# A change to a kernel

A Trainium2 kernel in raw Bass. Each change is traced through the code before it is run; then its result is given, and at the end why.

## The inputs

From the reference program:

~~~python
kernel_name = 'mk_recurrent_d2_jaxref_r8_8e7c6c'
~~~

The reference program's inputs, by name, type and shape:

~~~text
L0_attn_x: float32 [1, 2048, 128]
L0_attn_Wq: float32 [128, 128]
L0_attn_bq: float32 [128]
L0_attn_Wk: float32 [128, 128]
L0_attn_bk: float32 [128]
L0_attn_Wv: float32 [128, 128]
L0_attn_bv: float32 [128]
L0_ffn_Wqkv: float32 [384, 128]
L0_ffn_bqkv: float32 [384]
L0_ffn_Wo: float32 [128, 128]
L0_ffn_bo: float32 [128]
L0_ffn_g1: float32 [128]
L0_ffn_be1: float32 [128]
L0_ffn_g2: float32 [128]
L0_ffn_be2: float32 [128]
L0_ffn_Wg: float32 [8, 128]
L0_ffn_W1: float32 [8, 128, 512]
L0_ffn_b1: float32 [8, 512]
L0_ffn_W2: float32 [8, 512, 128]
L0_ffn_b2: float32 [8, 128]
L1_attn_W_qkv: float32 [128, 384]
L1_attn_W_out: float32 [128, 128]
L1_ffn_g1: float32 [128]
L1_ffn_g2: float32 [128]
L1_ffn_Wq: float32 [128, 128]
L1_ffn_Wkc: float32 [32, 128]
L1_ffn_Wvc: float32 [32, 128]
L1_ffn_Wo: float32 [128, 128]
L1_ffn_Wr: float32 [8, 128]
L1_ffn_expert_bias: float32 [8]
L1_ffn_sW1: float32 [128, 128]
L1_ffn_sW2: float32 [128, 128]
L1_ffn_sW3: float32 [128, 128]
L1_ffn_eW1: float32 [8, 128, 128]
L1_ffn_eW2: float32 [8, 128, 128]
L1_ffn_eW3: float32 [8, 128, 128]
~~~

## The kernel

This version passes the check below. Parts that the changes do not touch are left out, as marked.

~~~python
import math
from contextlib import ExitStack
import concourse.bass as bass
from concourse import mybir
P = 128
T = 2048
NT = T // P
D = 128
F32 = mybir.dt.float32
F32R = mybir.dt.float32r
BF16 = mybir.dt.bfloat16
I32 = mybir.dt.int32
# ... lines 13 to 24 left out
NC = T // CS
# ... lines 26 to 34 left out
DM = D // HM
SCM = float(DM) ** -0.5
R_ROWS = 3 * DM
M_ROWS = R_ROWS + 2
# ... lines 39 to 71 left out
EARLY = 9
TG = 4
NG = NT // TG
class Region:
    def __init__(self, tensor, size):
        self.tensor, self.size, self.at = tensor, size, 0
    def reset(self, at=0):
        self.at = at
    def take(self, *shape):
        words = 1
        for d in shape:
            words *= d
        assert self.at + words <= self.size, (self.at, words, self.size)
        a = self.tensor[:, self.at:self.at + words]
        self.at += words
        names = "abcd"[:len(shape)]
        if len(shape) == 1:
            return a
        return a.rearrange(f"p ({' '.join(names)}) -> p {' '.join(names)}", **dict(zip(names, shape)))
# ... lines 91 to 101 left out
def at(a, i):
# ... lines 103 to 106 left out
    return one.rearrange(f"p o {names} -> p (o {names.split()[0]}) {' '.join(names.split()[1:])}")
def over_tiles(tile):
    for i in range(NT):
        tile(i, i % 2, first=i == 0, more=i + 1 < NT)
# ... lines 111 to 123 left out
def cuts(sizes):
    at, found = 0, []
    for n in sizes:
        found.append((at, at + n))
        at += n
    return found
def bass_recurrent_two_layers(nc, A, out):
    with ExitStack() as ctx:
# ... lines 132 to 138 left out
        chunk_sums = nc.dram_tensor("chunk_sums", [NC, 2 * D], F32, kind="Internal").ap()
        region = Region(sb("region", [P, REGION]), REGION)
# ... lines 141 to 160 left out
        before = sb("before", [P, P])
# ... lines 162 to 170 left out
        mv = sb("mv", [P, NT, 2])
        vare = sb("vare", [P, NT])
        mhalf = sb("mhalf", [P, NT])
        rstd = sb("rstd", [P, NT])
# ... lines 175 to 179 left out
        upto = sb("upto", [P, E0, NT])
        scanmask = sb("scanmask", [P, E0, NT])
        cnt_i = sb("cnt_i", [P, E0], I32)
        pad = sb("pad", [P, E0])
        end = sb("end", [P, E0])
        base = sb("base", [P, E0])
        slot_f = sb("slot_f", [P, NT])
        slot = sb("slot", [P, NT], U32)
        wstart = sb("wstart", [P, WINDOWS, E0])
        wcmp = sb("wcmp", [P, WINDOWS, E0])
        wexp_f = sb("wexp_f", [P, WINDOWS])
        wexp = sb("wexp", [P, WINDOWS], I32)
        xg = region.take(GROUP, D)
        overlay = region.at
        prob = region.take(2, T)
        probT = region.take(2, 512)
        rmax = sb("rmax", [P, 2, 4])
        nmax = sb("nmax", [P, NT])
        rsum = sb("rsum", [P, NT, 2])
        bq_col = sb("bq_col", [P, 1])
        rinv = sb("rinv", [P, NT])
        region.reset(overlay)
        xgT = region.take(GROUP, P)
# ... lines 203 to 210 stand in the diff
        wq1, wk1, wv1, wout1, wmq, wmo, wr = (wl1[:, a:b] for a, b in cuts([D, D, D, D, D + 2 * DM, D, E1]))
        e13 = sb("e13", [P, ES, 2 * D])
        e2 = sb("e2", [P, ES, D])
        g1_cols = sb("g1_cols", [P, 2])
        rg1_col, rg2_col = g1_cols[:, 0:1], g1_cols[:, 1:2]
        eb_row = sb("eb_row", [P, E1])
        msq = sb("msq", [P, NT])
        rstdq = sb("rstdq", [P, NT])
        shift = sb("shift", [P, NT])
        each_group = [slice(TG * g, TG * (g + 1)) for g in range(NG)]
        region.reset()
        sm = region.take(2, H1, CS)
        p1T = region.take(H1 // 2, P)
        q1T = region.take(T)
        qk = region.take(2, 512)
        region.reset(8192)
        vz = region.take(2, 4 * GC, VZ)
        k4 = region.take(2, GC, HG, CS)
        xsum = region.take(NC)
        xcum = region.take(NC)
        cums = region.take(2, NC)
        mx1 = region.take(2, H1)
        rden = region.take(2 * P)
        kraw = region.take(512)
        region.reset(16384)
        qkv = region.take(NT, D + 2 * DM)
        ka = region.take(NT, M_ROWS)
        crossT = region.take(T)
        qtile2 = region.take(2, HM, M_ROWS)
        o1T = y[:, :, :].rearrange("p t d -> p (t d)")
        region.reset()
# ... lines 242 to 248 left out
        region.reset(6144)
# ... lines 250 to 256 left out
        region.reset(4352)
# ... lines 258 to 269 left out
        region.reset(6144)
# ... lines 271 to 279 left out
        s_x = [sem(f"s_x{g}") for g in range(NG)]
        s_w0 = sem("s_w0"); s_rows0 = sem("s_rows0"); s_wexp = sem("s_wexp")
        s_const = sem("s_const"); s_zero = sem("s_zero"); s_zeroed = sem("s_zeroed")
        dve_step = sem("dve_step"); pool_step = sem("pool_step"); act_step = sem("act_step")
        var_ready = [sem(f"var{n}_ready") for n in range(5)]
        rstd_ready = [sem(f"rstd{n}_ready") for n in range(5)]
# ... lines 286 to 295 left out
        gathered = [sem(f"gathered{g}") for g in range(NG)]
        s_out = sem("s_out"); fin_ready = sem("fin_ready")
        s_w1 = sem("s_w1")
        zn_ready = sem("zn_ready"); z_ready = sem("z_ready"); zs_ready = sem("zs_ready"); xn0_ready = sem("xn0_ready"); g_ready = sem("g_ready"); x1_ready = sem("x1_ready")
# ... lines 300 to 308 left out
        nx_ready = sem("nx_ready"); wmq_ready = sem("wmq_ready"); rstdq_ready = sem("rstdq_ready"); q_high_ready = sem("q_high_ready"); q_low_ready = sem("q_low_ready")
# ... lines 310 to 318 left out
        def window_experts(engine, i):
            _, e = nc.values_load_multi_w_load_instructions(
                wexp[0:1, bass.ds(i * GROUP, GROUP)], engines=(engine,), min_val=0, max_val=E0 - 1,
                skip_runtime_bounds_check_because="wexp is a count of experts, and taken to at most E0 - 1")
            return e
        small = NT // 2
        scores_of = lambda i: ps[:, 4 + (2 * (i % 2) if i < small else 0):8, :].rearrange("p b c -> p (b c)")[:, 0:(i + 1) * P]
        banks_of = lambda i: i // 4 + 1
        scores_before = lambda i: sum(banks_of(n) for n in range(i))
        probs_before = lambda i: i + max(0, i - small)
        prob_flat = prob.rearrange("p a b -> p (a b)")
        prob_of = lambda i: prob_flat[:, i % 4 * (T // 2):][:, 0:(i + 1) * P] if i < small else prob[:, i % 2, 0:(i + 1) * P]
        def bank(n):
            return ps[:, n, :]
        small = NT // 2
        early_order = [("mha", 0), ("mha", 1), ("mha", 2), ("norm", 0), ("mha", 3), ("project", 0), ("norm", 1), ("norm", 2), ("norm", 3)]
        early_order += [("turn_y", g) for g in range(NG)]
        early_order += [("scores", 0), ("scores", 1), ("logits", 0), ("values", 0), ("scores", 2), ("values", 1), ("ranks", 0)]
        for i in range(2, EARLY):
            if i + 1 < EARLY:
                early_order.append(("scores", i + 1))
            early_order.append(("values", i))
        after = {EARLY + 1: [("added", 0), ("added", 1)],
                 EARLY + 2: [("added", 2), ("added", 3)],
# ... lines 343 to 349 stand in the diff
            if i + 2 < NT:
                late_order.append(("scores", i + 2))
            late_order += after.get(i, [])
        attention_fill = {stage: NG + n for n, stage in enumerate(
            b for b in early_order + late_order if b[0] in ("values", "mha", "turn_y", "logits", "ranks"))}
        D_FILLS = dict(zip(
# ... lines 356 to 362 stand in the diff
                  9: [("kaT", 1), ("qkv", 6), ("product", 0), ("product", 1)],
                  10: [("v1", 3), ("qkv", 7)], 11: [("kaT", 2), ("cross", 0), ("product", 2), ("split", 3)],
                  12: [("kaT", 3), ("cross", 1), ("product", 3), ("weighted", 0), ("query_tile", 0), ("query_tile", 1)],
                  13: [("cross", 2), ("query", 0), ("weighted", 1), ("added1", 0)],
                  14: [("cross", 3), ("query", 1), ("weighted", 2), ("added1", 1)], 15: [("weighted", 3), ("added1", 2)]}
        chunk_order = []
        for i in range(NT + 2):
# ... lines 370 to 383 stand in the diff
                chunk_order.append(("chunk_turn", i - 1))
            chunk_order += more[2:]
            if i >= NT - 1:
                chunk_order += [("max0", u) for u in FIRST_MAXIMA[i - NT + 1]]
        chunk_order.append(("chunk_out", NT - 1))
        drains = dict(turn1=1, k1=1, q1=1, v1=2, qkv=1, kaT=1, cum=1, cross=1, query=1)
        fills = [("turn1", 0), ("q1", 0), ("v1", 0)] + [b for b in chunk_order if b[0] in drains]
        fill_of = {b: n for n, b in enumerate(fills)}
        drained_before, drained_by = {}, {}
        for n, b in enumerate(fills):
            drained_before[b] = drained_by[fills[n - 1]] if n else 0
            drained_by[b] = drained_before[b] + drains[b[0]]
        tokens = lambda g: slice(512 * g, 512 * (g + 1))
        fill_bank = lambda stage, g: {"turn1": 4, "k1": 5, "q1": 6, "v1": 7}[stage] if g == 0 and stage in ("turn1", "k1", "q1", "v1") else 1
        slot_of = lambda m: 4 * (m // 2 % 2) + 2 * (m // 4) + m % 2
        rows = lambda r, n: r.unsqueeze(1).broadcast_to([P, n, D])
        block = ctx.enter_context(nc.Block())
        @block.sync
        def _(sp):
            for g, r in enumerate(each_group):
                sp.dma_start(x[:, r, :], A["x"].rearrange("(t p) d -> p t d", p=P)[:, r, :]).then_inc(s_x[g], 16)
            sp.dma_start(w0[:, :], A["w0"]).then_inc(s_w0, 16)
            sp.dma_start(cols0[:, :], A["cols0"]).then_inc(s_w0, 16)
# ... lines 407 to 443 left out
        def _(pool):
# ... lines 445 to 450 left out
            link(pool.memset(mhalf[:, :], -0.5))
# ... lines 452 to 464 left out
            def inverse_deviation(n, g, eps):
                r = each_group[g]
                pool.wait_ge(var_ready[n], TG * (g + 1))
                link(pool.tensor_scalar(vare[:, r], mv[:, r, 1], eps, None, ALU.add))
                if n < 1:
                    pool.tensor_tensor(rstd[:, r], vare[:, r], mhalf[:, r], ALU.pow).then_inc(rstd_ready[n], 1)
                else:
                    link(pool.tensor_tensor(rstd[:, r], vare[:, r], mhalf[:, r], ALU.pow))
                    link(pool.tensor_tensor(shift[:, r], mv[:, r, 0], rstd[:, r], ALU.mult))
                    pool.tensor_scalar(shift[:, r], shift[:, r], -1.0, None, ALU.mult).then_inc(rstd_ready[n], 1)
            def inverse_root(n, g, eps):
                r = each_group[g]
                pool.wait_ge(var_ready[n], TG * (g + 1))
                link(pool.tensor_tensor(msq[:, r], mv[:, r, 0], mv[:, r, 0], ALU.mult))
                link(pool.tensor_tensor(msq[:, r], msq[:, r], mv[:, r, 1], ALU.add))
                link(pool.tensor_scalar(vare[:, r], msq[:, r], eps, None, ALU.add))
                pool.tensor_tensor(rstd[:, r], vare[:, r], mhalf[:, r], ALU.pow).then_inc(rstd_ready[n], 1)
            for g in range(NG):
                inverse_deviation(0, g, 1e-5)
            pool.wait_ge(s_w0, 48)
            pool.tensor_scalar(bq_col[:, :], cols0[:, 2:3], float(D) ** -0.5, None, ALU.mult).then_inc(bq_ready, 1)
# ... lines 486 to 489 left out
            for g in range(NG):
                inverse_deviation(1, g, 1e-5)
# ... lines 492 to 526 left out
                for t in range(TG * g, TG * (g + 1)):
                    pool.indirect_dma_start(out=moe[:, t, :], out_offset=None, in_=slots_out[:, :],
                                            in_offset=bass.IndirectOffsetOnAxis(ap=slot[:, t:t + 1], axis=0)).then_inc(gathered[g], 16)
            for g in range(NG):
                gather(g)
            pool.wait_ge(s_w1, 80)
            pool.tensor_scalar(wmq, wmq, rg1_col, None, ALU.mult).then_inc(wmq_ready, 1)
            pool.memset(vz[:, :, :, :], 0.0).then_inc(zeros_ready, 1)
            for g in range(NG):
                inverse_deviation(2, g, 1e-5)
            def rows_weighted(g):
                r = each_group[g]
                pool.wait_ge(z_ready, g + 1)
                pool.wait_ge(d_drained, attention_fill["values", TG * g + TG - 1] + 1)
                pool.tensor_tensor(s0[:, r, :], s0[:, r, :], moe[:, r, :], ALU.mult).then_inc(zs_ready, 1)
            def normalised(g):
                pool.wait_ge(rstd_ready[3], g + 1)
                for t in range(TG * g, TG * (g + 1)):
                    pool.tensor_scalar(xn[:, t, :], x[:, t, :], rstd[:, t:t + 1], shift[:, t:t + 1], ALU.mult, ALU.add).then_inc(xn0_ready, 1)
            rows_weighted(0)
            rows_weighted(1)
            inverse_deviation(3, 0, 1e-5)
            normalised(0)
            rows_weighted(2)
# ... lines 551 to 564 stand in the diff
                    pool.wait_ge(s_done, TG * (g - 1))
                for h in range(HG):
                    ins = pool.tensor_scalar(k4[:, g % 2, :, h, :], kraw[:, :].rearrange("p (c s) -> p c s", s=CS), mask4[:, h:h + 1],
                                             None, ALU.mult)
                ins.then_inc(k4_ready, 1)
            def split_keys(g):
                r = each_group[g]
                kv = qkv[:, r, D:D + DM]
                pool.wait_ge(high_ready, g + 1)
                pool.tensor_copy(ka[:, r, 2 * DM:3 * DM], ka[:, r, 0:DM]).then_inc(ka_ready, 1)
                pool.tensor_tensor(ka[:, r, DM:2 * DM].bitcast(F32R), kv, ka[:, r, 0:DM], ALU.subtract).then_inc(ka_ready, 1)
            def cross_product(g):
                pool.wait_ge(f_drained, max(drained_by["cum", 0], drained_by["q1", g]))
                if g >= 2:
                    pool.wait_ge(f_filled, fill_of["cross", g - 2] + 1)
                pool.tensor_tensor(qk[:, g % 2, :].rearrange("p (c s) -> p c s", s=CS),
                                   q1T[:, tokens(g)].rearrange("p (c s) -> p c s", s=CS),
                                   cums[:, 0, GC * g:GC * (g + 1)].unsqueeze(2).broadcast_to([P, GC, CS]), ALU.mult).then_inc(qk_ready, 1)
            def expert_halves(e):
                pool.wait_ge(eh_ready, e + 1)
                pool.tensor_tensor(el[e], e13[:, e, :], eh[e].bitcast(F32), ALU.subtract).then_inc(el_ready, 1)
            def cross_added(g):
                pool.wait_ge(cv_ready, 2 * g + 2)
                pool.wait_ge(n_ready, 2 * g + 2)
                pool.tensor_tensor(o1T[:, tokens(g)], o1T[:, tokens(g)], crossT[:, tokens(g)], ALU.add).then_inc(o1_ready, 1)
            def cross_weighted(g):
                pool.wait_ge(f_drained, drained_by["cross", g])
                c_ = crossT[:, tokens(g)].rearrange("p (c s) -> p c s", s=CS)
                v_ = cums[:, 1, GC * g:GC * (g + 1)].unsqueeze(2).broadcast_to([P, GC, CS])
# ... lines 594 to 600 stand in the diff
            def whole_sum(i, p, first):
                tiles = PIECES[p]
                o = sp[:, p % SUM_RING, :]
                held = lambda t: pm[:, t // 2 % HELD, t % 2 * HM * P:(t % 2 + 1) * HM * P]
                if not (first and p < SUM_RING):
                    pool.wait_ge(round_done, i * NR + p - SUM_RING + 1)
                pool.wait_ge(p_whole, i * NT + tiles[1] + 1)
                ins = pool.tensor_tensor(o, held(tiles[0]), held(tiles[1]), ALU.add)
                if len(tiles) == 3:
                    ins.then_inc(sum_step, 1)
                    pool.wait_ge(sum_step, i * (POOL_PIECES - 1) + p)
                    pool.wait_ge(p_whole, i * NT + tiles[2] + 1)
                    ins = pool.tensor_tensor(o, o, held(tiles[2]), ALU.add)
                ins.then_inc(sum_ready, 1)
            cross_added(NG - 1)
            def low_rows(g):
                pool.wait_ge(xh_ready, g + 1)
                pool.tensor_tensor(xl[g], xnT[:, tokens(g)], xh[g].bitcast(F32), ALU.subtract).then_inc(xl_ready, 1)
            def shared_tile(i, parity, first=False, more=True):
                for p in range(POOL_PIECES):
                    whole_sum(i, p, first)
                if 0 <= i - HALVES_TILE < ES:
                    expert_halves(i - HALVES_TILE)
# ... lines 624 to 629 left out
            def router_exponents(r, n):
                pool.wait_ge(rx_ready, n)
                pool.tensor_tensor(rw[:, r, :], euler[:, :, :], lg1[:, r, :], ALU.pow).then_inc(rpow_ready, 1)
            def weight_exponents(r, n):
                pool.wait_ge(rx_ready, n)
                pool.tensor_tensor(w2nd[:, r], euler[:, 0, 0:TG], w2nd[:, r], ALU.pow).then_inc(rpow_ready, 1)
# ... lines 636 to 638 left out
            inverse_root(4, NG - 1, 1e-6)
# ... lines 640 to 643 left out
            def finish(n, some):
                pool.wait_ge(g1_ready, n + 1)
                pool.tensor_tensor(y[:, some, :], y[:, some, :], s0[:, some, :], ALU.mult).then_inc(prod_ready, 1)
# ... lines 647 to 654 left out
        def _(dve):
            link = Link(dve, dve_step)
            def variances(n, g, src):
# ... lines 658 to 660 left out
                for t in range(TG * g, TG * (g + 1)):
                    dve.bn_aggr(mv[:, t, :], stats[:, t, :]).then_inc(var_ready[n], 1)
            def normalise(n, g, src, dst, ready=None):
                dve.wait_ge(var_ready[n], TG * (g + 1))
                dve.wait_ge(rstd_ready[n], g + 1)
                for t in range(TG * g, TG * (g + 1)):
                    ins = dve.tensor_scalar(dst[:, t, :], src[:, t, :], mv[:, t, 0:1], rstd[:, t:t + 1],
                                            ALU.subtract, ALU.mult)
# ... lines 669 to 677 left out
            for g in range(NG + 2):
                if g < NG:
                    dve.wait_ge(s_x[g], 16)
                    variances(0, g, x)
                if 0 <= g - 1 < NG:
# ... lines 683 to 694 left out
            def norm(g):
                r = each_group[g]
                dve.wait_ge(yn_ready, TG * (g + 1))
                link(dve.tensor_tensor(y[:, r, :], y[:, r, :], rows(g1_row, TG), ALU.mult))
                dve.tensor_tensor(y[:, r, :], y[:, r, :], rows(be1_row, TG), ALU.add).then_inc(y_ready, TG)
            def router(_):
# ... lines 701 to 707 left out
                link(dve.tensor_tensor(lg[:, :, :], lg[:, :, :], down_e[:, :, :], ALU.mult))
# ... lines 709 to 711 left out
            def places(_):
# ... lines 713 to 717 left out
                link(dve.tensor_tensor_scan(fl(upto), fl(scanmask), bank(k % 2)[:, NT * E0:2 * NT * E0], 0.0, ALU.mult, ALU.add))
# ... lines 719 to 725 left out
                link(dve.tensor_tensor_scan(end[:, :], ones[:, 0:E0], pad[:, :], 0.0, ALU.mult, ALU.add))
                link(dve.tensor_tensor(base[:, :], end[:, :], pad[:, :], ALU.subtract))
                link(dve.tensor_tensor(rank[:, :, :], rank[:, :, :], base[:, :].unsqueeze(2).broadcast_to([P, E0, NT]), ALU.add))
                link(dve.tensor_tensor(rank[:, :, :], rank[:, :, :], onehot[:, :, :], ALU.mult))
# ... lines 730 to 748 left out
            def attention_out(i):
# ... lines 750 to 755 left out
                dve.scalar_tensor_tensor(out=s0[:, i, :], in0=bank(k % 2)[:, 0:D], scalar=rinv[:, i:i + 1], in1=bv_row,
                                         op0=ALU.mult, op1=ALU.add).then_inc(d_drained, 1)
            turned_y = lambda g: drain(attention_fill["turn_y", g], yT[:, 512 * g:512 * (g + 1)])
            steps = dict(scores=row_max, values=attention_out, mha=residual, norm=norm, turn_y=turned_y, logits=router, ranks=places)
            for stage, i in early_order:
                if stage in steps:
                    steps[stage](i)
# ... lines 763 to 769 left out
            def mix(i, first=False, more=True):
# ... lines 771 to 777 left out
                if more:
# ... lines 779 to 789 left out
            mix(GROUPS - 1, more=False)
# ... lines 791 to 795 left out
            def gate_inputs(g):
                r = each_group[g]
                dve.wait_ge(zn_ready, TG * (g + 1))
                link(dve.tensor_tensor(moe[:, r, :], moe[:, r, :], rows(g2_row, TG), ALU.mult))
                dve.tensor_tensor(moe[:, r, :], moe[:, r, :], rows(be2_row, TG), ALU.add).then_inc(z_ready, 1)
            def gated(g):
# ... lines 802 to 804 left out
                link(dve.scalar_tensor_tensor(out=moe[:, r, :], in0=gt[:, r, :], scalar=1.0, in1=s0[:, r, :],
                                              op0=ALU.add, op1=ALU.mult))
                dve.scalar_tensor_tensor(out=x[:, r, :], in0=moe[:, r, :], scalar=0.5, in1=x[:, r, :],
                                         op0=ALU.mult, op1=ALU.add).then_inc(x1_ready, 1)
                dve.wait_ge(x1_ready, g + 1)
# ... lines 810 to 813 left out
            def turned1(g):
                drain1("turn1", g, xnT[:, tokens(g)], bank(fill_bank("turn1", g))).then_inc(f_drained, 1)
            def queries1(g):
                drain1("q1", g, q1T[:, tokens(g)], bank(fill_bank("q1", g))).then_inc(f_drained, 1)
            def values1(g):
# ... lines 819 to 822 left out
                drain1("v1", g, vz[CS:P, g % 2, :, :].rearrange("p n (x h d) -> p n x h d", x=3, h=2)[:, :, 0:3:2, 1, :],
                       bank(fill_bank("v1", g))[CS:P, :].rearrange("p (n e d) -> p n e d", e=2, d=D1)).then_inc(f_drained, 1)
            steps = dict(scores=row_max, values=attention_out, added=experts_added, inputs=gate_inputs, gated=gated, turn1=turned1, q1=queries1, v1=values1)
            for stage, i in late_order:
                if stage in steps:
                    steps[stage](i)
            def high_keys(g):
                r = each_group[g]
                dve.wait_ge(f_drained, drained_by["qkv", 2 * g + 1])
                dve.tensor_copy(ka[:, r, 0:DM].bitcast(F32R), qkv[:, r, D:D + DM]).then_inc(high_ready, 1)
            def keys_turned(g):
                drain1("kaT", g, kr[0:M_ROWS, tokens(g)], bank(1)[0:M_ROWS, :]).then_inc(f_drained, 1)
            def chunk_sums(_):
                dve.wait_ge(f_drained, drained_by["turn1", 3])
                link(dve.tensor_reduce(xsum[:, :], xnT[:, :].rearrange("p (c s) -> p c s", s=CS), AX.X, ALU.add))
                link(dve.tensor_scalar(xsum[:, :], xsum[:, :], 1.0 / CS, None, ALU.mult))
                link(dve.tensor_tensor_scan(xcum[:, :], ones[:, 0:NC], xsum[:, :], 0.0, ALU.mult, ALU.add))
                dve.tensor_tensor(xcum[:, :], xcum[:, :], xsum[:, :], ALU.subtract).then_inc(xsum_ready, 1)
            def cumulated(_):
                dve.wait_ge(f_filled, fill_of["cum", 0] + 1)
                link.mark(dve.tensor_copy(cums[:, 0, :], bank(1)[:, 0:NC]))
                link(dve.tensor_scalar(cums[:, 1, :], bank(1)[:, NC:2 * NC], 0.25, None, ALU.mult))
# ... lines 845 to 857 left out
            def chunk_out(i):
# ... lines 859 to 864 left out
                dve.tensor_tensor(o1T[:, (i - 1) * P:(i + 1) * P], parts[:, 0, :], rden[:, :], ALU.mult).then_inc(n_ready, 1)
# ... lines 866 to 870 left out
            def cut_maximum(i, parity):
                high, low = (qtile2[:, parity, :, R_ROWS + n] for n in range(2))
# ... lines 873 to 875 left out
                dve.wait_ge(m_step, i * MSTEPS + 1)
                dve.tensor_copy(high.bitcast(F32R), negm[:, :]).then_inc(m_step, 1)
                dve.wait_ge(m_step, i * MSTEPS + 2)
                dve.tensor_tensor(low.bitcast(F32R), negm[:, :], high, ALU.subtract).then_inc(m_step, 1)
            def last_sum(i):
                dve.wait_ge(round_done, i * NR + NR - SUM_RING)
                dve.wait_ge(p_whole, i * NT + NT)
                dve.tensor_tensor(sp[:, (NR - 1) % SUM_RING, :], pm[:, (PAIRS - 1) % HELD, 0:HM * P],
                                  pm[:, (PAIRS - 1) % HELD, HM * P:2 * HM * P], ALU.add).then_inc(last_sum_ready, 1)
            def shared_out(i):
                dve.wait_ge(o_turned, i + 1)
                if not isinstance(i, int) or i > 0:
                    dve.wait_ge(om_ready, i)
                o4 = bank(7).rearrange("p (h c) -> p h c", h=HM)
                parts = o4[:, :, 0:PARTS * DM].rearrange("p h (g d) -> p h d g", g=PARTS)
                dve.reciprocal(rsm[:, :], o4[:, :, PARTS * DM]).then_inc(om_read, 1)
                dve.tensor_reduce(ol[:, :, :], parts, AX.X, ALU.add).then_inc(om_read, 1)
            def shared_divided(i):
                dve.wait_ge(om_read, OSTEPS * i + 2)
                dst = at(om, i).rearrange("p (h d) -> p h d", h=HM)
                dve.tensor_tensor(dst, ol[:, :, :], rsm[:, :].unsqueeze(2).broadcast_to([P, HM, DM]), ALU.mult).then_inc(om_ready, 1)
            def query_tile(i, parity):
                q = at(qkv, i)[:, 0:D].rearrange("p (h d) -> p h d", h=HM)
# ... lines 899 to 906 stand in the diff
                if stage in steps:
                    steps[stage](i)
            cut_maximum(0, 0)
            chunk_out(NT - 1)
            def residual1(g):
                r = each_group[g]
                dve.wait_ge(mo_filled, g + 1)
                dve.tensor_tensor(xn[:, r, :], bank(7).rearrange("p (t d) -> p t d", t=TG), xn[:, r, :], ALU.add).then_inc(x2_ready, 1)
            def row_stats(g):
                dve.wait_ge(x2_ready, g + 1)
                for t in range(TG * g, TG * (g + 1)):
                    link.mark(dve.bn_stats(stats[:, t, :], xn[:, t, :]))
            def row_spread(g):
                link.wait()
                for t in range(TG * g, TG * (g + 1)):
                    dve.bn_aggr(mv[:, t, :], stats[:, t, :]).then_inc(var_ready[4], 1)
            def logits1(g):
                dve.wait_ge(lg_filled, g + 1)
                dve.tensor_tensor(lg1[:, each_group[g], :], bank(7)[:, 0:TG * E1].rearrange("p (t e) -> p t e", t=TG),
                                  eb_row[:, :].unsqueeze(1).broadcast_to([P, TG, E1]), ALU.add).then_inc(lg_ready, 1)
            def wide(a, r):
                return a[:, r].unsqueeze(2).broadcast_to([P, r.stop - r.start, E1])
            def router_differences(r):
# ... lines 930 to 932 left out
            def shares(r, exponents, n):
                dve.wait_ge(exponents, n)
                link(dve.tensor_reduce(mrow[:, r], rw[:, r, :], AX.X, ALU.add))
                link(dve.reciprocal(mrow[:, r], mrow[:, r]))
                link(dve.tensor_tensor(rw[:, r, :], rw[:, r, :], wide(mrow, r), ALU.mult))
# ... lines 938 to 940 left out
            def first_place(oh, r):
                link(dve.tensor_tensor(oh[:, r, :], oh[:, r, :], down_e[:, r, :], ALU.mult))
                link(dve.tensor_reduce(mrow[:, r], oh[:, r, :], AX.X, ALU.max))
                link(dve.tensor_tensor(oh[:, r, :], down_e[:, r, :], wide(mrow, r), ALU.is_equal))
            def without_first(r):
                link(dve.scalar_tensor_tensor(out=rw[:, r, :], in0=oh1[:, r, :], scalar=-2.0, in1=rw[:, r, :], op0=ALU.mult, op1=ALU.add))
# ... lines 947 to 949 left out
            def both_weights(r, exponents, n):
                dve.wait_ge(exponents, n)
                link(dve.tensor_scalar(w1st[:, r], w2nd[:, r], 1.0, None, ALU.add))
                link(dve.reciprocal(w1st[:, r], w1st[:, r]))
                link(dve.tensor_tensor(w2nd[:, r], w2nd[:, r], w1st[:, r], ALU.mult))
            def combined(r):
                link.mark(dve.tensor_tensor(ctmp[:, r, :], oh1[:, r, :], wide(w1st, r), ALU.mult))
                link(dve.tensor_tensor(oh2[:, r, :], oh2[:, r, :], wide(w2nd, r), ALU.mult))
                link(dve.tensor_tensor(comb[:, r, 1:ES], ctmp[:, r, :], oh2[:, r, :], ALU.add))
            early_rows = slice(0, NT - 2 * TG)
            def shared_tile(i, parity, first=False, more=True):
# ... lines 961 to 999 left out
            def expert_rows(j, e):
# ... lines 1001 to 1005 left out
                dve.tensor_tensor(h1T[:, n_ % 2, :], sg[:, n_ % 2, :], bank(2 * (n_ % 2) + 1), ALU.mult).then_inc(h1T_ready, 1)
            def add_expert(j, e):
# ... lines 1008 to 1010 left out
                for t in range(q_):
# ... lines 1012 to 1015 left out
                    dve.scalar_tensor_tensor(out=a_, in0=bank(4 + n_ % 2)[:, t * P:(t + 1) * P], scalar=c_, in1=a_,
                                             op0=ALU.mult, op1=ALU.add).then_inc(e_read, 1)
            def finish(some):
                dve.wait_ge(g1_ready, NCH + 1)
                link(dve.tensor_tensor(y[:, some, :], y[:, some, :], s0[:, some, :], ALU.mult))
                dve.tensor_tensor(y[:, some, :], y[:, some, :], x[:, some, :], ALU.add).then_inc(last_ready, 1)
            for j in range(NCH):
                for e in range(ES + 1):
# ... lines 1024 to 1031 left out
                    if j == 0 and e == 4:
                        residual1(NG - 1)
                    if j == 0 and e == 5:
                        row_stats(NG - 1)
                    if j == 0 and e == 6:
                        row_spread(NG - 1)
# ... lines 1038 to 1049 left out
                    if j == 1 and e == 4:
                        logits1(NG - 1)
# ... lines 1052 to 1078 left out
        def _(act):
# ... lines 1080 to 1096 left out
            def normalise(n, g, src, dst, ready):
                act.wait_ge(rstd_ready[n], g + 1)
                for t in range(TG * g, TG * (g + 1)):
                    act.activation(dst[:, t, :], src[:, t, :], ACT.Identity, bias=shift[:, t:t + 1],
                                   scale=rstd[:, t:t + 1]).then_inc(ready, 1)
# ... lines 1102 to 1109 left out
            def exponents(i, piece):
# ... lines 1111 to 1129 left out
            def score(i):
                waiting.extend(pieces_of(i))
                if i < 2 or i == EARLY:
                    while waiting:
                        exponents(*waiting.pop(0))
            def value(i):
                blocks = range(0, i + 1, 4)
                turned(i, blocks[:2])
                if waiting:
                    exponents(*waiting.pop(0))
                turned(i, blocks[2:3])
                while waiting:
                    exponents(*waiting.pop(0))
                turned(i, blocks[3:])
            steps = dict(scores=score, values=value)
            for stage, i in early_order:
                if stage in steps:
                    steps[stage](i)
# ... lines 1148 to 1169 left out
            def first_keys(heads):
                act.wait_ge(mask_ready, 1)
                act.wait_ge(k0_filled, 1)
                act.wait_ge(x1_ready, 2)
                for h in heads:
                    ins = act.activation(k4[:, 0, :, h, :], bank(fill_bank("k1", 0)).rearrange("p (c s) -> p c s", s=CS), ACT.Copy,
# ... lines 1176 to 1178 left out
            def keys1(g):
                act.wait_ge(f_filled, fill_of["k1", g] + 1)
# ... lines 1181 to 1183 left out
            def values1(g):
                act.wait_ge(f_filled, fill_of["v1", g] + 1)
# ... lines 1186 to 1189 left out
                act.activation(vz[0:CS, g % 2, :, :].rearrange("p n (x h d) -> p n x h d", x=3, h=2)[:, :, 0:3:2, 0, :],
                               bank(fill_bank("v1", g))[0:CS, :].rearrange("p (n e d) -> p n e d", e=2, d=D1), ACT.Copy).then_inc(f_drained, 1)
            def gate(g):
                r = each_group[g]
                act.wait_ge(z_ready, g + 1)
                act.activation(gt[:, r, :], moe[:, r, :], ACT.Tanh, scale=0.5).then_inc(g_ready, 1)
# ... lines 1196 to 1204 left out
            steps = dict(scores=score, values=late_value, gate=gate, v1=values1,
                         scaled=lambda g: normalise(2, g, moe, moe, zn_ready),
                         xn1=lambda g: normalise(3, g, x, xn, xn_ready))
            for stage, i in late_order:
                if stage in steps:
                    steps[stage](i)
            def projected1(u):
                W3 = D + 2 * DM
                act.wait_ge(rstdq_ready, 1)
                act.wait_ge(f_filled, fill_of["qkv", u] + 1)
                for n in range(2):
                    ins = act.activation(qkv[:, 2 * u + n, :], bank(1)[:, W3 * n:W3 * (n + 1)], ACT.Copy,
                                         scale=rstdq[:, 2 * u + n:2 * u + n + 1])
# ... lines 1218 to 1223 left out
            def chunk_exponents(i):
                act.wait_ge(s_read, i + 1)
                act.activation(sm[:, i % 2, :, :], sm[:, i % 2, :, :], ACT.Exp, scale=SC1).then_inc(p_ready, 1)
            def chunk_turned(i):
# ... lines 1228 to 1231 left out
                if i + 1 < NT:
                    chunk_exponents(i + 1)
            def queries(i, parity, first=False):
# ... lines 1235 to 1237 left out
                act.activation(qm[0:R_ROWS, parity, :], bank(7)[0:R_ROWS, :], ACT.Copy).then_inc(qm_ready, 1)
            def maxima(i, parity):
                act.wait_ge(m_turned, i + 1)
                act.activation(qr[0:M_ROWS, parity, :], bank(7)[0:M_ROWS, :], ACT.Copy).then_inc(mr_ready, 1)
# ... lines 1242 to 1245 left out
                    last = t + 1
                    act.wait_ge(round_done, (i - 1) * NR + round_of(last) + 1)
                    if piece_of(last) < POOL_PIECES:
                        act.wait_ge(sum_ready, (i - 1) * POOL_PIECES + piece_of(last) + 1)
                    else:
                        act.wait_ge(last_sum_ready, i)
                act.activation(pm[:, t // 2, t % 2 * HM * P:(t % 2 + 1) * HM * P], bank(SCORE_BANKS[n % 3]), ACT.Exp,
                               scale=SCM).then_inc(p_whole, 1)
            def sums(i):
                act.wait_ge(round_done, i * NR + NR)
                if not isinstance(i, int) or i > 0:
                    act.wait_ge(o_turned, i)
                act.activation(oT[:, :], bank(6), ACT.Copy).then_inc(oT_ready, 1)
            def query_tile(i, parity, first=False):
                if not first:
                    act.wait_ge(m_turned, i - 1)
                q = at(qkv, i)[:, 0:D].rearrange("p (h d) -> p h d", h=HM)
                act.activation(qtile2[:, parity, :, 0:DM].bitcast(F32R), q, ACT.Copy).then_inc(q_high_ready, 1)
                act.activation(qtile2[:, parity, :, DM:2 * DM].bitcast(F32R), q, ACT.Copy).then_inc(tile_ready, 1)
            def first_queries(i):
                act.wait_ge(f_filled, fill_of["query", i] + 1)
                act.activation(qm[0:R_ROWS, i, :], bank(1)[0:R_ROWS, :], ACT.Copy).then_inc(f_drained, 1)
            act.wait_ge(s_w1, 80)
# ... lines 1269 to 1275 stand in the diff
            act.wait_ge(f_drained, drained_by["query", 1])
            act.sem_inc(qm_ready, 2)
            maxima(0, 0)
            def rows1_projected(g):
                act.wait_ge(s1_filled, g + 1)
                act.activation(s0[:, each_group[g], :].rearrange("p t d -> p (t d)"), bank(7), ACT.Copy).then_inc(s1_ready, 1)
            def outputs_turned(g):
                act.wait_ge(omT_filled, g + 1)
                act.activation(xnT[:, tokens(g)], bank(7), ACT.Copy).then_inc(omT_ready, 1)
            def scaled_rows(g, some):
                act.wait_ge(rstd_ready[4], g + 1)
                act.wait_ge(omT_ready, g + 1)
                for t in some:
                    act.activation(om[:, TG * g + t, :], xn[:, TG * g + t, :], ACT.Copy,
                                   scale=rstd[:, TG * g + t:TG * g + t + 1]).then_inc(nx_ready, 1)
            def rows_turned1(g):
                act.wait_ge(nxT_filled, g + 1)
                act.activation(xnT[:, tokens(g)], bank(7), ACT.Copy, scale=rg2_col).then_inc(nxT_ready, 1)
            def high_rows(g):
                act.wait_ge(nxT_ready, g + 1)
                act.activation(xh[g], xnT[:, tokens(g)], ACT.Copy).then_inc(xh_ready, 1)
            drained = dict(s1=rows1_projected, omT=outputs_turned, nxT=rows_turned1)
            def shared_tile(i, parity, first=False, more=True):
                if still(i, 2):
                    query_tile(i + 2, parity)
                for k in range(PAIRS):
# ... lines 1302 to 1307 left out
                    if k == TURN_SLOT // 2 and more:
# ... lines 1309 to 1332 left out
            for j in range(NCH):
                for e in range(ES):
# ... lines 1335 to 1339 left out
                    if j == 0 and e == 2:
                        outputs_turned(NG - 1)
                    if j == 0 and e in (3, 5):
                        high_rows((e - 1) // 2)
                    if j == 0 and e == 8:
                        scaled_rows(NG - 1, range(TG))
                    if j == 1 and e == 1:
                        rows_turned1(NG - 1)
                    if j == 1 and e == 2:
                        high_rows(NG - 1)
# ... lines 1350 to 1354 left out
        def _(pe):
# ... lines 1356 to 1374 left out
            W = dict(q=w0[:, 0:D], k=w0[:, D:2 * D], v=w0[:, 2 * D:3 * D], vf=w0[:, 3 * D:4 * D], o=w0[:, 4 * D:5 * D])
# ... lines 1376 to 1399 left out
            def logits(_):
                o = d_fill(attention_fill["logits", 0])
                pe.wait_ge(d_drained, attention_fill["turn_y", NG - 1] + 1)
# ... lines 1403 to 1457 left out
            def turn_next(g):
                o = fill("turn1", g)
# ... lines 1460 to 1467 left out
            def keys1(g):
                if g == 0:
                    pe.wait_ge(s_w1, 80)
                    pe.wait_ge(f_drained, drained_by["turn1", 0])
                    pe.matmul(bank(fill_bank("k1", 0)), wk1, xnT[:, tokens(0)], start=True, stop=True).then_inc(k0_filled, 1)
                    return
                pe.matmul(fill("k1", g), wk1, xnT[:, tokens(g)], start=True, stop=True).then_inc(f_filled, 1)
            def queries1(g):
                pe.matmul(fill("q1", g), wq1, xnT[:, tokens(g)], start=True, stop=True).then_inc(f_filled, 1)
            def values1(g):
                o = fill("v1", g)
# ... lines 1479 to 1484 left out
            steps = dict(scores=scores, values=values, mha=mha, project=project, turn_y=turn_y, logits=logits, ranks=ranks)
            for stage, i in early_order:
                if stage in steps:
                    steps[stage](i)
            pe.wait_ge(wexp_ready, 1)
            pe.wait_ge(s_wexp, 64)
            pe.wait_ge(d_drained, attention_fill["values", EARLY - 1] + 1)
            pe.wait_ge(prob_ready, probs_before(EARLY))
# ... lines 1493 to 1515 left out
            def mix(i, first=False, more=True):
# ... lines 1517 to 1524 left out
                if more:
# ... lines 1526 to 1532 left out
            mix(GROUPS - 1, more=False)
            pe.wait_ge(og_ready, GROUPS * GROUP)
            steps = dict(scores=scores, values=values, turn1=turn_next, q1=queries1, v1=values1)
            for stage, i in late_order:
                if stage in steps:
                    steps[stage](i)
# ... lines 1539 to 1550 left out
            def turn_keys(g):
                o = fill("kaT", g)
                pe.wait_ge(ka_ready, 2 * g + 2)
                for t in range(TG):
                    ins = pe.transpose(o[0:M_ROWS, P * t:P * (t + 1)], ka[:, TG * g + t, :], ident[:, :])
                ins.then_inc(f_filled, 1)
            def cumulate(_):
                o = fill("cum", 0)
# ... lines 1559 to 1565 left out
            def chunk_scores(i):
                g, p = i // TG, i % 2
                pe.wait_ge(f_drained, drained_by["q1", g])
                pe.wait_ge(k4_ready, g + 1)
                if i == 1:
                    pe.wait_ge(f_drained, drained_by["v1", 0])
# ... lines 1572 to 1589 left out
            def chunk_turn(i):
# ... lines 1591 to 1597 left out
            def chunk_weigh(i):
                g, o = i // TG, bank(0)
                pe.wait_ge(pT_ready, i + 1)
                pe.wait_ge(f_drained, drained_by["v1", g])
# ... lines 1602 to 1617 left out
            def turn1(k0, src, ready, first):
# ... lines 1619 to 1626 left out
            def seven(drained, count):
                while last_use:
                    pe.wait_ge(*last_use.pop())
                last_use.append((drained, count))
                return bank(7)
            def turn_queries(i, parity, first=False):
# ... lines 1633 to 1635 left out
                for h in range(HM):
                    ins = pe.transpose(bank(7)[0:R_ROWS, P * h:P * (h + 1)], qtile2[:, parity, h, 0:R_ROWS], ident[:, :])
                ins.then_inc(q_turned, 1)
            def turn_maxima(i, parity):
                pe.wait_ge(m_step, 3 * i + 3)
                seven(mr_ready, i + 1)
                for h in range(HM):
                    ins = pe.transpose(bank(7)[0:M_ROWS, P * h:P * (h + 1)], qtile2[:, parity, h, :], ident[:, :])
                ins.then_inc(m_turned, 1)
            def maximum(i, u, parity, first=False):
# ... lines 1646 to 1654 left out
                pe.matmul(bank(FIRST_BANKS[u % 5] if first else MAX_BANKS[(i * MU + u) % 3]), qm[0:R_ROWS, parity, h * P:(h + 1) * P], kr[0:R_ROWS, c:c + 512],
                          start=True, stop=True).then_inc(mx_filled, 1)
            def scores_t(i, t, parity, first):
# ... lines 1658 to 1662 left out
                pe.matmul(bank(SCORE_BANKS[n % 3]), kr[0:M_ROWS, t * P:(t + 1) * P], qr[0:M_ROWS, parity, :],
# ... lines 1664 to 1685 left out
            def first_queries(i):
# ... lines 1687 to 1689 left out
                for h in range(HM):
                    ins = pe.transpose(o[0:R_ROWS, P * h:P * (h + 1)], qtile2[:, i, h, 0:R_ROWS], ident[:, :])
# ... lines 1692 to 1700 left out
            steps = dict(turn1=turn_next, k1=keys1, q1=queries1, v1=values1, qkv=project1, kaT=turn_keys, cum=cumulate, cross=cross,
                         query=first_queries, max0=first_maximum,
                         chunk_scores=chunk_scores, chunk_turn=chunk_turn, chunk_weigh=chunk_weigh)
            for stage, i in chunk_order:
                if stage in steps:
                    steps[stage](i)
# ... lines 1707 to 1739 left out
            prepared = dict(s1=project_rows, omT=turn_outputs, mo=project_outputs, nxT=turn_rows1, lg=logits1)
            def shared_tile(i, parity, first=False, more=True):
                for t in range(NT):
# ... lines 1743 to 1750 left out
                    if t == TURN_SLOT and more:
# ... lines 1752 to 1798 left out
def layouts(np, i):
# ... lines 1800 to 1802 left out
    return dict(
# ... lines 1804 to 1832 left out
~~~

## The check

Each version is built for the chip and then run in the instruction-level simulator with its race detector on. The run must end, and the outputs must be finite and agree with the reference within bounds. A version can fail by a data race, a semaphore race, a deadlock, NaN or inf, wrong values, a read of memory that it has not written, or a refusal by the build. The simulator fills memory that was never written with NaN and refuses most reads of bytes that still belong to an earlier tile.

## Change 1, to the kernel above

~~~diff
--- before.py
+++ after.py
@@ -203,8 +203,7 @@
         w1s = region.take(GROUP, F0)
         hT = region.take(GROUP, F0)
         og = sb("og", [P, GROUP, D])
-        region.reset(12288)
-        gt = region.take(NT, D)
+        gt = y[:, :, :]
         moe = vfT[:, :].rearrange("p (t d) -> p t d", t=NT)
         yT = xn[:, :, :].rearrange("p t d -> p (t d)")
         wl1 = sb("wl1", [P, 3 * D + D + (D + 2 * DM) + D + E1])
@@ -343,7 +342,7 @@
                  EARLY + 3: [("scaled", 0), ("scaled", 1), ("inputs", 0), ("inputs", 1)],
                  EARLY + 4: [("gate", 0), ("gate", 1), ("scaled", 2), ("scaled", 3), ("gated", 0), ("inputs", 2), ("gated", 1)],
                  EARLY + 5: [("gate", 2), ("turn1", 0), ("inputs", 3), ("gated", 2)],
-                 EARLY + 6: [("q1", 0), ("v1", 0), ("gate", 3), ("gated", 3), ("xn1", 1)]}
+                 EARLY + 6: [("q1", 0), ("v1", 0), ("gate", 3), ("xn1", 1), ("xn1", 2)]}
         late_order = [("scores", EARLY), ("scores", EARLY + 1)]
         for i in range(EARLY, NT):
             late_order.append(("values", i))
@@ -356,7 +355,8 @@
             ("xnT", "attention"),
             (a for a, _ in cuts([4, len(attention_fill)]))))
         A_FILLS = dict(zip(("proj", "turn"), (a for a, _ in cuts([16, sum(i // 4 + 1 for i in range(NT))]))))
-        beside = {0: [("turn1", 1), ("xn1", 2)], 1: [("k1", 1), ("q1", 1), ("expand", 1), ("xn1", 3)], 2: [("v1", 1), ("turn1", 2)],
+        beside = {0: [("turn1", 1)], 1: [("k1", 1), ("q1", 1), ("expand", 1), ("gated", 3)],
+                  2: [("v1", 1), ("turn1", 2), ("xn1", 3)],
                   3: [("turn1", 3), ("qkv", 0), ("qkv", 1)], 4: [("k1", 2), ("q1", 2), ("expand", 2), ("split", 0), ("xsum", 0)],
                   5: [("qkv", 2), ("qkv", 3)], 6: [("v1", 2), ("kaT", 0), ("split", 1)], 7: [("qkv", 4), ("qkv", 5)],
                   8: [("k1", 3), ("q1", 3), ("expand", 3), ("cum", 0), ("split", 2)],
@@ -370,14 +370,18 @@
             more = beside.get(i, [])
             if i < NT:
                 chunk_order.append(("chunk_scores", i))
-            chunk_order += more[0:1]
+            chunk_order += more[0:1] if i else []
             if i < NT:
                 chunk_order.append(("chunk_max", i))
             if i >= 2:
                 chunk_order.append(("chunk_weigh", i - 2))
             chunk_order += more[1:2]
+            if i == 1:
+                chunk_order.append(("exponents", 0))
             if i < NT:
                 chunk_order.append(("chunk_difference", i))
+            if i == 0:
+                chunk_order += more
             if 2 <= i <= NT:
                 chunk_order.append(("chunk_out", i - 2))
             if 1 <= i <= NT:
@@ -551,14 +555,6 @@
             inverse_deviation(3, 1, 1e-5)
             inverse_deviation(3, 2, 1e-5)
             rows_weighted(3)
-            inverse_deviation(3, 3, 1e-5)
-            pool.wait_ge(rstd_ready[3], NG)
-            link(pool.tensor_tensor(msq[:, :], mv[:, :, 1], rstd[:, :], ALU.mult))
-            link(pool.tensor_tensor(msq[:, :], msq[:, :], rstd[:, :], ALU.mult))
-            link(pool.tensor_scalar(msq[:, :], msq[:, :], 1e-6, None, ALU.add))
-            pool.tensor_tensor(rstdq[:, :], msq[:, :], mhalf[:, :], ALU.pow).then_inc(rstdq_ready, 1)
-            pool.wait_ge(x1_ready, NG)
-            link(pool.memset(ka[:, :, R_ROWS:M_ROWS], 1.0))
             def expand_keys(g):
                 pool.wait_ge(f_drained, drained_by["k1", g])
                 if g >= 2:
@@ -594,7 +590,16 @@
                 pool.tensor_tensor(c_, c_, v_, ALU.mult).then_inc(cv_ready, 1)
                 pool.wait_ge(cv_ready, 2 * g + 1)
                 pool.tensor_tensor(c_, c_, v_, ALU.add).then_inc(cv_ready, 1)
-            steps = dict(expand=expand_keys, split=split_keys, product=cross_product, weighted=cross_weighted, added1=cross_added)
+            def rows_normalised(g):
+                inverse_deviation(3, g, 1e-5)
+                pool.wait_ge(rstd_ready[3], NG)
+                link(pool.tensor_tensor(msq[:, :], mv[:, :, 1], rstd[:, :], ALU.mult))
+                link(pool.tensor_tensor(msq[:, :], msq[:, :], rstd[:, :], ALU.mult))
+                link(pool.tensor_scalar(msq[:, :], msq[:, :], 1e-6, None, ALU.add))
+                pool.tensor_tensor(rstdq[:, :], msq[:, :], mhalf[:, :], ALU.pow).then_inc(rstdq_ready, 1)
+                pool.wait_ge(x1_ready, NG)
+                link(pool.memset(ka[:, :, R_ROWS:M_ROWS], 1.0))
+            steps = dict(gated=rows_normalised, expand=expand_keys, split=split_keys, product=cross_product, weighted=cross_weighted, added1=cross_added)
             for stage, i in chunk_order:
                 if stage in steps:
                     steps[stage](i)
@@ -899,8 +904,7 @@
                 dve.wait_ge(q_high_ready, i + 1)
                 dve.tensor_tensor(qtile2[:, parity, :, 2 * DM:3 * DM].bitcast(F32R), q, qtile2[:, parity, :, 0:DM],
                                   ALU.subtract).then_inc(q_low_ready, 1)
-            dve.wait_ge(x1_ready, NG)
-            steps = dict(turn1=turned1, q1=queries1, v1=values1, split=high_keys, kaT=keys_turned, xsum=chunk_sums, cum=cumulated,
+            steps = dict(gated=gated, turn1=turned1, q1=queries1, v1=values1, split=high_keys, kaT=keys_turned, xsum=chunk_sums, cum=cumulated,
                          chunk_max=chunk_max, chunk_difference=chunk_difference, chunk_out=chunk_out,
                          query_tile=lambda i: query_tile(i, i % 2), max0=lambda u: maximum(0, u))
             for stage, i in chunk_order[:-1]:
@@ -1269,7 +1273,7 @@
             steps = dict(k1=keys1, v1=values1, qkv=projected1, cross=cross, query=first_queries,
                          xn1=lambda g: normalise(3, g, x, xn, xn_ready),
                          query_tile=lambda i: query_tile(i, i, first=True),
-                         chunk_scores=lambda i: chunk_exponents(0) if i == 0 else None, chunk_turn=chunk_turned)
+                         exponents=chunk_exponents, chunk_turn=chunk_turned)
             for stage, i in chunk_order:
                 if stage in steps:
                     steps[stage](i)
~~~

### Trace

1. Hunks in order.
 - `gt` moves from region word 12288 (NT*D = 2048 words) to `y[:, :, :]`, [P, 16, 128].
 - `after[EARLY+6]` drops `("gated", 3)` and gains `("xn1", 2)`.
 - `beside`: row 0 keeps `turn1 1`; row 1 gains `gated 3` fourth; row 2 gains `xn1 3` third.
 - The chunk_order loop: at i=0 the `more` list goes after chunk_difference; at i=1 `("exponents", 0)` precedes chunk_difference.
 - Pool: the block from inverse_deviation(3, 3) to the `ka` memset becomes `rows_normalised`, run at `gated`.
 - DVE: `dve.wait_ge(x1_ready, NG)` goes and `gated` joins the chunk steps.
 - ACT: chunk_exponents(0) runs at `exponents` instead of chunk_scores 0.

2. Order by hand.
 - i=0: scores 0, max 0, (more[1:2] empty), difference 0, turn1 1, (more[2:] empty). `turn1 1` appears once.
 - i=1: scores 1, k1 1, max 1, q1 1, exponents 0, difference 1, turn 0, expand 1, gated 3.
 - i=2: scores 2, v1 1, max 2, weigh 0, turn1 2, difference 2, out 0, turn 1, xn1 3.
 - i=3: scores 3, turn1 3, and so on.
 The fill order is still turn1 1, k1 1, q1 1, v1 1, turn1 2, turn1 3; the fill and drain tables are computed from this same list, so the counts follow.

3. Does `gt` in `y` overwrite a live y? y belongs to layer 0: `norm` writes it and `turn_y` reads it early. The body of `experts_added` is left out, but it sits at EARLY+1 and EARLY+2. ACT's gate(g) opens with `act.wait_ge(z_ready, g + 1)`. z_ready comes from gate_inputs(g), which waits zn_ready, which follows ACT's normalise(2, g) and therefore `rstd_ready[2]` and `var_ready[2]`, computed from the added moe of group g. So the last layer-0 read of y that the names suggest precedes the gate by a semaphore chain. PE's reads by turn_y lie far behind that: the router and the whole expert pass come after their drains.

4. Does layer 1 overwrite `gt` before gated(3) reads it? o1T is y too. chunk_out writes `o1T[:, (i - 1) * P:(i + 1) * P]`, first for i=1, which stands at loop trip 3; gated 3 stands at the end of trip 1 on the same DVE queue. The gt read is wrapped in `link(...)`, and `dve.wait_ge(x1_ready, g + 1)` follows it. Token columns 0..255 are also not group 3's 1536..2047. Pool's cross_added(0) comes at trip 13, after `n_ready`. The WAW with ACT's gate write closes through g_ready, unless gated's omitted lines 802 to 804 lack that wait; they are unchanged and gt was read there before.

5. What did the removed DVE wait cover? Nothing on DVE that gated(3), then in the late list, did not already cover with `dve.wait_ge(x1_ready, g + 1)`; the order that mattered was the gt reads before region writes such as k4. With gt out of the region that need is gone. Could qT or w2 still be read when chunk_max 0 writes mx1 or chunk_difference 0 writes sm? DVE's attention_out(15), in late_order, drains the values-15 fill, so PE has finished reading qT and w2 by then. ACT's writes of qT precede those PE reads.

6. Pool expand(1) now runs before any x1_ready wait. It writes `k4[:, 1]` after `pool.wait_ge(f_drained, drained_by["k1", g])`. That drain is ACT's keys1(1), after PE's k1 1, which awaits DVE's turned1(1) through the fill chain; all the late work of PE and DVE on the region is behind it. Old region users are ordered.

7. `rows_normalised(3)`: `var_ready[3]` must reach 16. gated(0..2) in late_order give 12 if the omitted lines 810 to 813 hold the variances as before; gated(3) in chunk_order gives the rest. Pool reaches it after rows_weighted(3), which supplies zs 4 for gated(3). Had the Pool waited before rows_weighted(3), there would be a loop; it does not. The msq/rstdq chain keeps every `link`, and `pool.wait_ge(rstd_ready[3], NG)` remains with its waits. `ka` ones are set before split_keys(0) at trip 4. ACT's projected1(0) at trip 3 waits rstdq_ready, which Pool can give without anything from trip 3.

8. Can trips 0 to 3 deadlock? PE: scores 0, turn1 1 (needs xn rows of group 1, ACT late), scores 1, k1 1 (needs turned1 1 from DVE, after difference 0), q1 1 (needs keys1 1), turn 0 (needs p_ready 1). ACT: keys1(1), exponents(0) on s_read 1, then chunk_turned(0). DVE: max 0, difference 0, turned1 1, max 1, q1 1, difference 1, gated 3. Difference 0 needs no exponent. In trip 1 ACT needs s_read 2 inside chunk_turned(0) for chunk_exponents(1); DVE gives it at difference 1 without p_ready from ACT, since sm parity 1 is unused yet. No cycle shows.

9. Trip 2: ACT runs values1(1), chunk_turned(1) with chunk_exponents(2), then xn1 3, which waits `rstd_ready[3]` 4. Pool needs gated(3) and expand(1), both from trip 1. gated(3) needs g_ready 4 and zs 4, both late work. PE's turn1 2 needs xn rows of group 2, now written in ACT's late list. turn1 3 at trip 3 needs xn1 3, issued already at trip 2. The increments of xn_ready keep the order 1, 2, 3.

10. Late ACT: xn1 2 waits `rstd_ready[3]` >= 3. Pool's inverse_deviation(3, 2) needs var 12 from DVE gated 2 at EARLY+5, which needs gate 2 and rows_weighted(2), both earlier. It precedes rows_weighted(3) on Pool, and DVE's gated 2 does not await rows_weighted(3). Writing xn for group 2 destroys yT there, whose readers (logits) finished in the early part, exactly as for group 1.

11. Operands: y is SBUF fp32 in [P, NT, D] form, legal for ACT output and DVE input. No PSUM bank changes, and the region shrinks in use.

12. Weighing: no fault found. The riskiest access is ACT's gate write into y; it is closed by `act.wait_ge(z_ready, g + 1)` before it and, on the later side, by the linked gt read ahead of chunk_out(1). Left-out bodies (experts_added, chunk_max, chunk_difference) carry the residual risk. The forecast is a pass.

Verdict before the run: it passes the check (chance of passing: 84 in 100).

### Result

The version passed the check. It also gave the right result on a Trainium2 chip.

## Why change 1 passed

A near version failed with a data race:

~~~text
RaceCondition: Single-core race (core 0)
READ(region) without proper synchronization with prior op WRITE(region) which is Pool instruction #140, but this READ is only synchronized with Pool instructions through #139.
Prior Instruction I-412 :  PL TensorScalarPtr wait:S[f_drained]>=6 out=[dt.float32@region_set+13312:[[23872, 128], [256, 8], [1, 64]]] in=[dt.float32@region_set+15776:[[23872, 128], [1, 512]], dt.float32@mask4_set:[[4, 128], [1, 1]]] op0=AluOpType.mult reverse0=False op1=AluOpType.bypass reverse1=False apply_transpose=False is_tensor_scalar_addr=False is_scalar_tensor_tensor=False is_tensor_tensor_scan=False negate_second_output=False 
[cut]
~~~

From that version to this one:

~~~diff
--- before.py
+++ after.py
@@ -204,6 +204,5 @@
         hT = region.take(GROUP, F0)
         og = sb("og", [P, GROUP, D])
-        region.reset(12288)
-        gt = region.take(NT, D)
+        gt = y[:, :, :]
         moe = vfT[:, :].rearrange("p (t d) -> p t d", t=NT)
         yT = xn[:, :, :].rearrange("p t d -> p (t d)")
@@ -357,5 +356,5 @@
             (a for a, _ in cuts([4, len(attention_fill)]))))
         A_FILLS = dict(zip(("proj", "turn"), (a for a, _ in cuts([16, sum(i // 4 + 1 for i in range(NT))]))))
-        beside = {0: [("turn1", 1)], 1: [("k1", 1), ("q1", 1), ("exponents", 0), ("expand", 1), ("gated", 3)],
+        beside = {0: [("turn1", 1)], 1: [("k1", 1), ("q1", 1), ("expand", 1), ("gated", 3)],
                   2: [("v1", 1), ("turn1", 2), ("xn1", 3)],
                   3: [("turn1", 3), ("qkv", 0), ("qkv", 1)], 4: [("k1", 2), ("q1", 2), ("expand", 2), ("split", 0), ("xsum", 0)],
@@ -378,4 +377,6 @@
                 chunk_order.append(("chunk_weigh", i - 2))
             chunk_order += more[1:2]
+            if i == 1:
+                chunk_order.append(("exponents", 0))
             if i < NT:
                 chunk_order.append(("chunk_difference", i))
~~~

The easiest break is the old home of `gt`. `region.reset(12288)` gave it words 12288..14335, so tiles 12..15 held 13824..14335. The near message shows a Pool write at `region_set+13312`, pattern `[256, 8], [1, 64]`: this is `k4[:, 1, :, 0, :]` from `expand_keys(1)`. Two of its eight 64-word runs, at 13824 and 14080, reach group 3's tiles.

In the kernel before the change, `pool.wait_ge(x1_ready, NG)` preceded every expand, so each `gt` read was over. The change puts that wait in `rows_normalised`, after `("expand", 1)`. Expand 1 now waits only on `f_drained` >= 6, which does not cover `gated(3)`. The READ the message cites is likely `in0=gt[:, r, :]` on DVE; its instruction is cut off.

`gt = y[:, :, :]` removes the shared bytes, and y's next writer, `chunk_out(1)`, follows gated 3 on the same queue, behind the `link(...)` on its gt read. The deciding rule, in the code and the Trainium skill's overview, is that engines are ordered only through semaphores.

The other differing line, `chunk_order.append(("exponents", 0))`, puts exponents 0 before `chunk_turn` 0 on ACT. In the near version it came after, likely a deadlock; the message of that run shows only the race.

The trace in hindsight. Step 5 decided it: it named the order that mattered, `gt` reads before region writes such as `k4`, and that this is gone "With gt out of the region". Step 6 saw that expand 1 now runs before any `x1_ready` wait; neither worked out the overlapping words. Steps 3, 4, 7 and 8 lean on left-out bodies, among them `experts_added`, the head of `gated`, the variances after it, `chunk_difference` and `chunk_turn`. The pass settles those doubts for this schedule, including the step 8 deadlock question.

To carry over. When work is moved past a wait that let another engine reuse its buffer, compare the word ranges of the buffer and of the reuser, and check that a semaphore still orders them or that the bytes are now separate.
